# A change to a kernel

A Trainium2 kernel in raw Bass. Each change is traced through the code before it is run; then its result is given, and at the end why.

## The inputs

From the reference program:

~~~python
kernel_name = 'mk_conv_attn_hybrid_d4_conv_nchw128_r2_2c6f0f'
~~~

The reference program's inputs, by name, type and shape:

~~~text
x: float32 [8, 64, 32, 32]
L0_conv_w_theta: float32 [32, 64]
L0_conv_w_phi: float32 [32, 64]
L0_conv_w_g: float32 [32, 64]
L0_conv_w_last: float32 [64, 32]
L1_conv_w_d: float32 [64, 64, 9]
L1_conv_b_d: float32 [64]
L1_conv_w_u: float32 [64, 64, 9]
L1_conv_b_u: float32 [64]
L1_conv_w_r: float32 [64, 64, 9]
L1_conv_b_r: float32 [64]
L1_conv_w_l: float32 [64, 64, 9]
L1_conv_b_l: float32 [64]
L2_attn_Wq: float32 [512, 64]
L2_attn_Wk: float32 [512, 64]
L2_attn_Wv: float32 [512, 64]
L2_attn_Wu: float32 [64, 512]
L2_attn_bu: float32 [64]
L2_ffn_sigma: float32 [16]
L2_ffn_phi: float32 [2048, 16]
L2_ffn_M_u: float32 [4, 3, 64, 64]
L2_ffn_M_phi_plus: float32 [4, 16, 64, 64]
L2_ffn_M_phi_minus: float32 [4, 16, 64, 64]
L2_ffn_log_weights: float32 [4]
L2_ffn_gumbel: float32 [4]
L3_attn_Wq: float32 [64, 64]
L3_attn_bq: float32 [64]
L3_attn_Wk: float32 [64, 64]
L3_attn_bk: float32 [64]
L3_attn_Wv: float32 [64, 64]
L3_attn_bv: float32 [64]
L3_attn_Wo: float32 [64, 64]
L3_attn_bo: float32 [64]
L3_ffn_gate_w: float32 [32, 64]
L3_ffn_gate_b: float32 [32]
L3_ffn_weight1: float32 [32, 65, 256]
L3_ffn_weight2: float32 [32, 257, 64]
~~~

## The kernel

This version passes the check below. Parts that the changes do not touch are left out, as marked.

~~~python
import numpy as np
from contextlib import ExitStack
import concourse.bass as bass
from concourse import mybir
from concourse.alu_op_type import AluOpType as ALU
F32 = mybir.dt.float32
BF16 = mybir.dt.bfloat16
F16 = mybir.dt.float16
ACT = mybir.ActivationFunctionType
AX = mybir.AxisListType
ds = bass.ds
B, C, H, W = 8, 64, 32, 32
T = H * W
P = 2 * C
G = B // 2
HALF = (slice(0, C), slice(C, P))
BANK = 512
TAPS = 9
PAIRS = W // 2
# ... lines 20 to 25 stand in the diff
    def sb(name, shape, dt=F32):
        return ctx.enter_context(nc.sbuf_tensor(name, shape, dt))
    def pb(name, shape, dt=F32):
        return ctx.enter_context(nc.psum_tensor(name, shape, dt))
    def sem(name):
        return nc.alloc_semaphore(name=name)
    return sb, pb, sem
def setup_stage(nc, m, ins):
    WARM = 24
    with ExitStack() as ctx:
        sb, pb, sem = open_pools(nc, ctx)
        w_in, ident_ok, zeroed, const_ok, warm = sem("w_in"), sem("ident_ok"), sem("pads_zeroed"), sem("const_ok"), sem("warmed")
        warm_ps = pb("warm_ps", [P, P])
        with nc.Block() as block:
            def load_x(eng, p):
                for q in range(2):
                    eng.dma_start(m.x[HALF[p], 2 * q:2 * q + 2, :], ins["x"][4 * q + p:4 * q + 4:2].rearrange("g c h w -> c g (h w)")).then_inc(m.x_in[q], 16)
            @block.sync
            def _(sp):
                sp.dma_start(m.w_proj[2 * CB:3 * CB, :], ins["L0_conv_w_g"]).then_inc(w_in, 16)
                sp.dma_start(m.w_last[:, :], ins["L0_conv_w_last"]).then_inc(w_in, 16)
                load_x(sp, 0)
            @block.scalar
            def _(act):
                act.dma_start(m.w_proj[0:CB, :], ins["L0_conv_w_theta"]).then_inc(w_in, 16)
                act.dma_start(m.w_proj[CB:2 * CB, :], ins["L0_conv_w_phi"]).then_inc(w_in, 16)
                load_x(act, 1)
                act.wait_ge(w_in, 64)
            @block.tensor
            def _(pe):
                pe.wait_ge(ident_ok, 1)
                for n in range(WARM):
                    mm = nc.tensor.matmul(warm_ps[:, :], m.ident[:, :], m.ident[:, :], start=True, stop=True)
                mm.then_inc(warm, 1)
            @block.gpsimd
            def _(pool):
                nc.gpsimd.memset(m.ident[:, :], 0.0).then_inc(zeroed, 1)
                nc.gpsimd.memset(m.average[:, :], 0.0).then_inc(zeroed, 1)
                pool.wait_ge(zeroed, 2)
                nc.gpsimd.affine_select(out=m.ident[:, :], in_=m.ident[:, :], compare_op=ALU.not_equal, fill=1.0,
                                        base=0, pattern=[[-1, P]], channel_multiplier=1).then_inc(ident_ok, 1)
                pool.wait_ge(ident_ok, 1)
                for p in range(2):
                    nc.gpsimd.memset(m.average[HALF[p], p * C:(p + 1) * C], 1.0 / C).then_inc(const_ok, 1)
            @block.vector
            def _(dve):
# ... lines 72 to 76 left out
                nc.vector.tensor_tensor(m.centre[:, :], m.ident[:, :], m.average[:, :], ALU.subtract)
                nc.vector.tensor_copy(m.ident_bf[:, :], m.ident[:, :])
CB = C // 2
QUAD = 4
NQ = B // QUAD
def nonlocal_stage(nc, m, extra):
    NB = T // P
# ... lines 84 to 88 left out
    with ExitStack() as ctx:
        sb, pb, sem = open_pools(nc, ctx)
# ... lines 91 to 93 left out
        vt = scratch[:, 2 * NQ * T:2 * NQ * T + NB * B * CB].rearrange("p (k b c) -> p k b c", k=NB, b=B)
# ... lines 95 to 98 left out
        last = sb("nl_last", [P, QUAD, C])
# ... lines 100 to 126 left out
        with nc.Block() as block:
            @block.gpsimd
            def _(pool):
                nc.gpsimd.memset(proj[:, :, :, :], 0.0).then_inc(cleared, 1)
                nc.gpsimd.memset(last[:, :, :], 0.0).then_inc(cleared, 1)
# ... lines 132 to 144 left out
                for par in range(2):
                    for p in range(2):
                        nc.gpsimd.tensor_copy(
                            m.rows[HALF[par], :, p::2, PADP:PADP + PAIRS].rearrange("c h g q -> c g h q"),
# ... lines 149 to 151 left out
            def _(pe):
                for p in range(2):
                    mm = nc.tensor.matmul(ps[2][HALF[p], 0:3 * CB], m.w_proj[:, :], m.ident[0:3 * CB, 0:3 * CB], start=True, stop=True)
                mm.then_inc(wt_ok, 1)
                for im in range(QUAD):
                    mm = nc.tensor.matmul(ps[3][rows_of(im), 0:C], m.w_last[:, :], m.ident[0:C, 0:C], start=True, stop=True)
# ... lines 158 to 178 left out
                def score(s):
                    q, k, pair = s // (2 * NB), s // 2 % NB, s % 2
# ... lines 181 to 189 left out
                    for j, im in enumerate((2 * pair, 2 * pair + 1)):
# ... lines 191 to 200 left out
                def score_t(u):
                    q, c, k = u // (NH * NB), u // NB % NH, u % NB
                    out = [ring[(2 * u + im // 2) % 3][:, (im % 2) * BANK:(im % 2 + 1) * BANK] for im in range(QUAD)]
                    def shifted(pair, start):
                        for im in (2 * pair, 2 * pair + 1):
# ... lines 206 to 242 left out
                def output(w, pair):
                    pe.wait_ge(y_c, w + 1)
                    use_out()
                    for im in (2 * pair, 2 * pair + 1):
                        for par in range(2):
                            mm = nc.tensor.matmul(o_ps[HALF[par], (im % 2) * BANK // 2:(im % 2 + 1) * BANK // 2], last[:, im, :], heads[w % 2][:, par::2],
                                                  start=True, stop=True)
                    mm.then_inc(o_ok, 1)
                def turn_scale(w):
# ... lines 252 to 254 left out
                    for k in range(NB // NH):
                        mm = nc.tensor.matmul(o_ps[:, k * P:(k + 1) * P], wide[:, q, c * NB // NH + k, :, :].rearrange("p i c -> p (i c)"), m.ident[:, :],
# ... lines 257 to 285 left out
            def _(act):
                act.wait_ge(lt_ok, 1)
                act.wait_ge(cleared, 4)
                for im in range(QUAD):
                    nc.scalar.copy(last[rows_of(im), im, :], ps[3][rows_of(im), 0:C]).then_inc(lt_c, 1)
                act.wait_ge(q_ok, 1)
                nc.scalar.copy(theta[0], ps[0][:, :]).then_inc(q_act, 1)
                act.wait_ge(q_act, 1)
                nc.scalar.copy(theta_b[HALF[1], 0, :], theta[0][HALF[0], :]).then_inc(q_act, 1)
                act.wait_ge(q_ok, 3)
                nc.scalar.copy(theta[1], ps[2][:, :]).then_inc(q_act, 1)
                for n in range(ROWS):
                    s, j = n // 2, n % 2
                    q, k, im = n // (NB * QUAD), n // QUAD % NB, n % QUAD
                    if n == 2:
                        act.wait_ge(v_ok, 1)
                        nc.scalar.copy(vt[:, :, 0:QUAD, :].rearrange("p k (g a) c -> p k g (a c)", g=2), ps[2][:, :].rearrange("p (g k c) -> p k g c", g=2, k=NB)).then_inc(v_c, 1)
# ... lines 303 to 307 left out
                for j in range(2 * UNITS):
                    u, pair = j // 2, j % 2
                    act.wait_ge(t_ok, j + 1)
                    if u >= 2 and pair == 0:
                        act.wait_ge(a_ok, u - 1)
                    nc.scalar.activation(probs_t[u % 2][:, 2 * pair:2 * pair + 2, :].rearrange("p a n -> p (a n)"), ring[j % 3][:, :], ACT.Exp).then_inc(p_ok, 1)
            @block.vector
            def _(dve):
# ... lines 316 to 328 left out
                def cut(q):
# ... lines 330 to 332 left out
                    nc.vector.tensor_tensor(rest[:, q, :, :], nmax[:, q, :, :], pieces[:, q, :, :, 0], ALU.subtract).then_inc(cut_step, 1)
# ... lines 334 to 336 left out
                    nc.vector.tensor_tensor(pieces[:, q, :, :, 2], rest[:, q, :, :], pieces[:, q, :, :, 1], ALU.subtract).then_inc(cut_ok, 1)
# ... lines 338 to 343 left out
                for n in range(ROWS):
                    s, j = n // 2, n % 2
                    q, k, im = n // (NB * QUAD), n // QUAD % NB, n % QUAD
                    if n == 2:
                        dve.wait_ge(v_ok, 2)
                        nc.vector.tensor_copy(vt[:, :, QUAD:B, :].rearrange("p k (g a) c -> p k g (a c)", g=2), ps[3][:, :].rearrange("p (g k c) -> p k g c", g=2, k=NB)).then_inc(v_c, 1)
# ... lines 350 to 361 left out
                scale(1)
                uses = 0
                def use_out():
                    nonlocal uses
                    uses += 1
                    dve.wait_ge(o_ok, uses)
                def take_shift(c):
                    use_out()
                    nc.vector.tensor_copy(shift_t[1][:, c * BANK:(c + 1) * BANK], o_ps).then_inc(turn_c, 1)
                    dve.wait_ge(turn_c, c + 2)
                    dve.sem_inc(o_c, 1)
                def take_scale(w):
                    use_out()
                    nc.vector.tensor_copy(scale_t[w % 2][:, :], o_ps).then_inc(o_c, 1)
                def take_heads(w):
                    dve.wait_ge(a_ok, NB * (w + 1))
                    if w >= 2:
                        dve.wait_ge(o_ok, first_out[w - 2] + 1)
                    dve.wait_ge(o_c, scale_use[w])
                    nc.vector.tensor_tensor(heads[w % 2][:, :], y_ps, scale_t[w % 2][:, :], ALU.mult).then_inc(y_c, 1)
                def add(w, pair):
                    q, c = w // NH, w % NH
                    use_out()
                    dst = m.rows[:, c * H // NH:(c + 1) * H // NH, QUAD * q + 2 * pair:QUAD * q + 2 * pair + 2, PADP:PADP + PAIRS]
                    nc.vector.tensor_tensor(dst, o_ps.rearrange("p (b h q) -> p h b q", b=2, h=H // NH), dst, ALU.add).then_inc(o_c, 1)
                dve.wait_ge(placed, 4)
                scale_use, first_out = [], []
                for w in range(GROUPS_Y):
                    if w:
                        first_out.append(uses + 1)
                        add(w - 1, 0)
                        add(w - 1, 1)
                    if w == 0:
                        take_shift(0)
                    take_scale(w)
                    scale_use.append(uses)
                    if w == 0:
                        take_shift(1)
                    take_heads(w)
                add(GROUPS_Y - 1, 0)
                add(GROUPS_Y - 1, 1)
            extra(block)
def conv_passes(nc, m, lines, first, tag, extra, beside=None):
    LINES = H
# ... lines 406 to 418 stand in the diff
            return n if n <= FWD else 2 * FWD - n
        def taps_of(n):
            return first if n <= FWD else first + 1
        with nc.Block() as block:
            @block.tensor
            def _(pe):
                if beside is not None:
                    beside.tensor_first(pe)
                for n in range(1, FWD + BWD + 1):
                    odd = n % 2
# ... lines 429 to 444 stand in the diff
                        beside.tensor(pe, n)
            @block.vector
            def _(dve):
                for k in range(2):
                    nc.vector.memset(high[k][:, :, :], 0.0).then_inc(padded, 1)
                    nc.vector.memset(low[k][:, :, :], 0.0).then_inc(padded, 1)
                dve.wait_ge(padded, 4)
# ... lines 452 to 474 stand in the diff
            def _(act):
# ... lines 476 to 498 stand in the diff
        return self.grid[:, ds(pair * 2 + par, 1), :, PADP:PADP + PAIRS].rearrange("p l b q -> p (l b) q")
    def fetch(self, copy, dst, pair, par):
        return copy(dst, self.at(pair, par))
    refetch = fetch
    def keep(self, copy, line, pair, par):
# ... lines 504 to 509 stand in the diff
        return self.cols[:, ds(pair * 2 + par, 1), :, PADP:PADP + PAIRS].rearrange("p l b q -> p (l b) q")
    def column(self, pair, par, hp):
        return self.rows[HALF[par], hp::2, :, ds(PADP + pair, 1)].rearrange("c r b a -> c b (r a)")
    def token(self, pair, par, hp, p):
        x = self.x[HALF[p], :, :].rearrange("c g (r a w) -> c g r a w", a=2, w=W)
        return x[:, :, :, hp, ds(pair * 2 + par, 1)].rearrange("c g r w -> c g (r w)")
    def fetch(self, copy, dst, pair, par):
        for hp in range(2):
            last = copy(dst[HALF[hp], :, :], self.column(pair, par, hp))
        return last
    def refetch(self, copy, dst, pair, par):
        return copy(dst, self.at(pair, par))
# ... lines 522 to 531 stand in the diff
        def others(block, saved, n):
            weights.stores(block)
            spectral_mixing(nc, m, block, mixing_step, weights)
        conv_passes(nc, m, RowLines(m), 0, "v", others, weights)
def horizontal_passes(nc, m):
    lines = ColumnLines(m)
    def ends(block, saved, n):
        @block.gpsimd
        def _(pool):
            for hp in range(2):
                for p in range(2):
                    src = m.rows[HALF[0], hp::2, p::2, PADP:PADP + 1].rearrange("c r g a -> c g (r a)")
                    nc.gpsimd.tensor_copy(lines.token(0, 0, hp, p), src)
            pool.wait_ge(saved, n)
            lines.store(nc.gpsimd.tensor_copy, lines.at(W // 2 - 1, 1), W // 2 - 1, 1)
    conv_passes(nc, m, lines, 2, "h", ends)
def layernorm_stage(nc, m, out_piece, tag, extra=None, by_token=None):
    N = G * T // BANK
    TP = BANK // P
    AHEAD = 3
    with ExitStack() as ctx:
        sb, pb, sem = open_pools(nc, ctx)
        square = [sb(f"square{tag}{k}", [P, 2 * TP, C]) for k in range(2)]
        var, dev, inv = (sb(f"{n}{tag}", [P, N, 2 * TP]) for n in ("var", "dev", "inv"))
        scaled = [sb(f"scaled{tag}{k}", [P, 2 * TP, C]) for k in range(2)] if by_token is None else None
        centred = [pb(f"centred{tag}{k}", [P, 2 * TP, C]) for k in range(AHEAD + 1)]
        back = [pb(f"back{tag}{k}", [P, BANK]) for k in range(2)]
        cen_ok, sq_ok, var_ok, dev_ok, inv_ok, scaled_ok, back_ok, out_ok = (sem(n + tag) for n in (
            "centred_ready", "square_ready", "var_ready", "dev_ready", "inv_ready", "scaled_ready", "turned_back", "normed_ready"))
        def scaled_piece(u):
            return scaled[u % 2][:, :, :] if by_token is None else by_token(u)
        with nc.Block() as block:
            @block.tensor
            def _(pe):
                def centre(u):
                    if u > AHEAD:
                        pe.wait_ge(scaled_ok, u - AHEAD)
                    for j in range(TP):
                        mm = nc.tensor.matmul(centred[u % (AHEAD + 1)][:, 2 * j:2 * j + 2, :].rearrange("p a c -> p (a c)"),
                                              m.x_flat[:, u * BANK + j * P:u * BANK + (j + 1) * P], m.centre[:, :], start=True, stop=True)
                    mm.then_inc(cen_ok, 1)
                for u in range(AHEAD):
                    centre(u)
                for u in range(N):
                    if u + AHEAD < N:
                        centre(u + AHEAD)
                    pe.wait_ge(scaled_ok, u + 1)
                    if u >= 2:
                        pe.wait_ge(out_ok, u - 1)
                    for j in range(TP):
                        mm = nc.tensor.transpose(back[u % 2][:, j * P:(j + 1) * P], scaled_piece(u)[:, 2 * j:2 * j + 2, :].rearrange("p a c -> p (a c)"), m.ident[:, :])
                    mm.then_inc(back_ok, 1)
            @block.scalar
            def _(act):
                for u in range(N + AHEAD):
                    if u < N:
                        act.wait_ge(cen_ok, u + 1)
                        if u >= 2:
                            act.wait_ge(var_ok, u - 1)
                        nc.scalar.activation(square[u % 2][:, :, :], centred[u % (AHEAD + 1)][:, :, :], ACT.Square).then_inc(sq_ok, 1)
                    if 1 <= u <= N:
                        act.wait_ge(var_ok, u)
                        nc.scalar.activation(dev[:, u - 1, :], var[:, u - 1, :], ACT.Sqrt, bias=m.eps[:, 0:1], scale=1.0 / C).then_inc(dev_ok, 1)
                    if u >= AHEAD:
                        act.wait_ge(back_ok, u - AHEAD + 1)
                        nc.scalar.copy(out_piece(u - AHEAD), back[(u - AHEAD) % 2][:, :].rearrange("p (c n) -> p c n", n=P)).then_inc(out_ok, 1)
            @block.vector
            def _(dve):
                for u in range(N + 1):
                    if u < N:
                        dve.wait_ge(sq_ok, u + 1)
                        nc.vector.tensor_reduce(var[:, u, :], square[u % 2][:, :, :], axis=AX.X, op=ALU.add).then_inc(var_ok, 1)
                    if u:
# ... lines 605 to 609 left out
                        nc.vector.tensor_tensor(scaled_piece(u - 1), centred[(u - 1) % (AHEAD + 1)][:, :, :],
# ... lines 611 to 660 left out
def window_attention_stage(nc, m, phi_rows):
# ... lines 662 to 666 left out
    with ExitStack() as ctx:
        sb, pb, sem = open_pools(nc, ctx)
        queries = sb("queries", [P, 2, NW, HP, SUB])
        xt = [sb(f"win_xt{k}", [P, 4, P]) for k in range(RING)]
        before = sb("win_before", [WINDOW, P])
# ... lines 672 to 682 left out
        (padded, q_ok, q_act, q_dve, s_ok, cleared, sub_ok, p_ok, pt_ok, pt_act, pt_dve, z_ok, max_ok, sum_ok, inv_ok, n_ok,
         zt_c, o_ok, o_c) = (sem("w_" + n) for n in (
             "padded", "queries", "queries_act", "queries_dve", "scores", "before_cleared", "shifted", "probs", "probs_turned", "pt_act", "pt_dve",
             "heads", "max", "sum", "inv", "normed", "heads_taken", "out", "added"))
# ... lines 687 to 694 left out
        with nc.Block() as block:
# ... lines 696 to 711 left out
            def _(pool):
                nc.gpsimd.memset(before[:, :], 0.0).then_inc(cleared, 1)
                nc.gpsimd.memset(probs[:, :, KEYS:C], 0.0).then_inc(padded, 1)
# ... lines 715 to 722 left out
            def _(pe):
# ... lines 724 to 731 left out
                def scores(i):
# ... lines 733 to 740 left out
                    for p in range(2):
                        for jj in range(2):
                            for high in range(2):
                                for c in range(2):
                                    for r in range(2):
                                        j = 4 * high + 2 * jj + c
                                        mm = nc.tensor.matmul(scored[HALF[c], r, 4 * p + 2 * jj + high, :], queries[HALF[r], p, j, :, :].rearrange("p h n -> p (h n)"),
                                                              image(p, r)[HALF[r], i, j * SUB:j * SUB + KEYS], start=False, stop=True, skip_group_check=True)
                    mm.then_inc(s_ok, 1)
                def turn_probs(i):
# ... lines 751 to 754 left out
                    else:
                        pe.wait_ge(padded, 1)
                    for r in range(2):
                        for p in range(2):
                            for jj in range(2):
                                v = 8 * r + 4 * p + 2 * jj
                                mm = nc.tensor.transpose(t_ps[:, r, p, jj, :], probs[:, v:v + 2, :].rearrange("p a n -> p (a n)"), m.ident[:, :])
# ... lines 762 to 769 left out
                def attend(i):
# ... lines 771 to 775 left out
                    for p in range(2):
                        for t in range(4):
                            for high in range(2):
                                rows = slice(high * C, high * C + KEYS)
                                for r in range(2):
                                    mm = nc.tensor.matmul(z_ps[HALF[r], high, p, t, :, :].rearrange("p h n -> p (h n)"), xt[i % RING][rows, t, p * C:(p + 1) * C],
# ... lines 782 to 832 left out
            def _(dve):
# ... lines 834 to 841 left out
                def shift(i):
# ... lines 843 to 845 left out
                    for r in range(2):
                        some = slice(r * NT // 2, (r + 1) * NT // 2)
                        nc.vector.tensor_tensor(shifted[:, some, :], scored[:, r, :, :], rmax[:, some].to_broadcast([P, NT // 2, KEYS]), ALU.subtract).then_inc(sub_ok, 1)
                def sums(i):
# ... lines 850 to 852 left out
                    nc.vector.tensor_reduce(rsum[:, :], probs[:, :, 0:KEYS], axis=AX.X, op=ALU.add).then_inc(sum_ok, 1)
# ... lines 854 to 858 left out
                def add(i):
                    dve.wait_ge(o_ok, i + 1)
                    x = m.x_flat[:, i * CHUNK:(i + 1) * CHUNK]
                    nc.vector.scalar_tensor_tensor(out=x, in0=o_ps, scalar=m.win_bias[:, 0:1], in1=x, op0=ALU.add, op1=ALU.add).then_inc(o_c, 1)
                def body(i):
                    if loops(i, 1):
                        largest(i + 1)
                    if loops(i, -1):
                        add(i - 1)
# ... lines 868 to 881 left out
                add(LAST)
# ... lines 883 to 903 left out
def spectral_stage(nc, m):
# ... lines 905 to 909 left out
    with ExitStack() as ctx:
        sb, pb, sem = open_pools(nc, ctx)
# ... lines 912 to 922 left out
        (u_ok, apart_ok, ar_set, zero, ut_ok, ut_hi, ut_c, p_ok, p_c, ar_ok, mix_ok, o_c) = (sem("st_" + n) for n in (
            "u", "apart", "taps_stacked", "zeroed", "ut", "ut_high", "ut_taken", "shared", "shared_taken", "ar_done", "mixed", "added"))
# ... lines 925 to 930 left out
        def turned(g, part):
            bank = t_ps[:, :] if g or part == 0 else o_ps[:, part - 1, :, :].rearrange("p b n -> p (b n)")
            n = len(PARTS[part])
            return bank[:, 0:n * SPAN].rearrange("p (i a b c) -> p b i a c", i=n, a=2, b=2)
# ... lines 935 to 943 left out
        with nc.Block() as block:
# ... lines 945 to 955 left out
            def _(pool):
                for g in range(G):
# ... lines 958 to 961 left out
                    nc.gpsimd.tensor_tensor(du[:, ::-1], source[:, 0:SPAN], source[:, SPAN:2 * SPAN], ALU.subtract).then_inc(u_ok, 1)
# ... lines 963 to 979 left out
            def _(pe):
                def turn(g, part):
# ... lines 982 to 984 left out
                    for n, s in enumerate(PARTS[part]):
                        for par in range(2):
                            src = u if s < SPANS else du
                            first = (SPAN * (SPANS - 1 - s) if s < SPANS else 0) + 1 - par
                            mm = nc.tensor.transpose(turned(g, part)[:, :, n, par, :], src[:, first:first + SPAN - 1:2], m.ident[:, :])
                    mm.then_inc(ut_ok, 1)
                def product(out, g, j, b, s, table, lo, first, last):
                    for n, (hu, hf) in enumerate(PRODUCTS):
                        for a in range(2):
                            mm = nc.tensor.matmul(out[HALF[a], :, :], ut[g % 2][:, hu, b, s, a, :],
                                                  table[:, hf, 2 * j:2 * j + 2, lo + 1 - a:lo + 1 - a + SPAN],
                                                  start=first and n == 0, stop=last and n == len(PRODUCTS) - 1, skip_group_check=True)
# ... lines 997 to 1039 left out
                def autoregressive(g):
# ... lines 1041 to 1046 left out
                    for late in range(2):
                        for seg, (lo, cnt) in enumerate(SEGMENTS):
                            for par in range(2):
                                first = (0 if late else AR - 1) + lo + par
                                bank = (lo // (T // 2), par)
                                mm = nc.tensor.matmul(out_of(lo, cnt, par), ar[:, SCALES - 1 - seg, late, :],
                                                      apart[:, :, first:first + cnt - 1:2], start=bank not in opened, stop=False, skip_group_check=True)
                                opened.add(bank)
# ... lines 1055 to 1083 left out
            def _(act):
                def take_high(g, part):
                    act.wait_ge(ut_ok, len(PARTS) * g + part + 1)
                    nc.scalar.copy(tokens(g, 0, part), turned(g, part)).then_inc(ut_hi, 1)
                for later in parts_at(0, -1):
                    take_high(*later)
                for g in range(G):
                    for j in range(KP):
                        for later in parts_at(g, j):
                            take_high(*later)
                        for b in range(2):
# ... lines 1095 to 1097 left out
                            for r in range(2):
                                act.wait_ge(y_ok[r], done + 1)
                                nc.scalar.copy(sums[:, :, b, summed(r)], y_ps[r][:, :, :]).then_inc(y_c[r], 1)
# ... lines 1101 to 1103 left out
                            nc.scalar.copy(shared[done % 2][:, :, :], p_ps[:, :, :]).then_inc(p_c, 1)
            @block.vector
            def _(dve):
                def take_low(g, part):
                    dve.wait_ge(ut_hi, len(PARTS) * g + part + 1)
                    nc.vector.tensor_tensor(tokens(g, 1, part), turned(g, part), tokens(g, 0, part), ALU.subtract).then_inc(ut_c, 1)
                for later in parts_at(0, -1):
                    take_low(*later)
                for g in range(G):
                    for j in range(KP):
                        for later in parts_at(g, j):
                            take_low(*later)
                        for b in range(2):
# ... lines 1117 to 1120 left out
                            for r, op in ((2, ALU.add), (3, ALU.subtract)):
# ... lines 1122 to 1124 left out
                    for b in range(2):
                        for par in range(2):
                            x = m.x[HALF[b], g, par::2].rearrange("c (h n) -> c h n", h=2)
                            last = nc.vector.tensor_tensor(x, o_ps[HALF[par], :, b, :], x, ALU.add)
                    last.then_inc(o_c, 1)
# ... lines 1130 to 1134 left out
def linear_attention_stage(nc, m, ins):
# ... lines 1136 to 1139 left out
    with ExitStack() as ctx:
        sb, pb, sem = open_pools(nc, ctx)
# ... lines 1142 to 1151 left out
        (kv_ok, kv_c, ke_ok, mn_ok, phi_ok, s_ok, s_c, ksum, q_ok, qe_ok, pq_ok, v_ok, d_ok, h_ok, t_ok, t_c, o_ok, o_c, ones_ok) = (
            sem("l_" + n) for n in ("kv", "kv_taken", "key_exp", "key_min", "phi_k", "sums", "sums_masked", "key_sums", "q", "q_exp", "phi_q", "heads",
                                    "den", "normed", "turned", "turned_taken", "out", "added", "ones"))
        def tiles(u):
            return range(u * HT4, (u + 1) * HT4)
        with nc.Block() as block:
# ... lines 1158 to 1161 left out
            def _(pe):
# ... lines 1163 to 1191 left out
                for g in range(G):
# ... lines 1193 to 1203 left out
                    for n, half in enumerate(HALVES):
# ... lines 1205 to 1207 left out
                        for t in range(HT4):
                            mm = nc.tensor.transpose(s_ps[half][:, t * P:(t + 1) * P], heads[:, half * HT4 + t, :], m.ident[:, :])
# ... lines 1210 to 1222 left out
            def _(act):
# ... lines 1224 to 1237 left out
                for g in range(G):
                    if g + 1 < G:
                        exp_queries(g + 1)
                    for n, half in enumerate(HALVES):
# ... lines 1242 to 1244 left out
                        nc.scalar.copy(heads_t[:, half * BANK:(half + 1) * BANK], s_ps[half][:, :]).then_inc(t_c, 1)
# ... lines 1246 to 1248 left out
            def _(dve):
                def take_keys(u):
# ... lines 1251 to 1253 left out
                    nc.vector.tensor_tensor(kv[u % 2][:, :, 0:2 * P], big[u % 2][:, :, :],
                                            m.lin_rows[:, :, :].rearrange("p a (b c) -> p b (a c)", b=1).to_broadcast([P, HT4, 2 * P]), ALU.add).then_inc(kv_c, 1)
                def phi_keys(u):
                    dve.wait_ge(mn_ok, u + 1)
                    nc.vector.scalar_tensor_tensor(out=kv[u % 2][:, :, 0:P], in0=kv[u % 2][:, :, 0:P], scalar=0.0, in1=key_e[u % 2][:, :, :],
                                                   op0=ALU.max, op1=ALU.add).then_inc(phi_ok, 1)
# ... lines 1260 to 1263 left out
                def phi_queries(g):
                    dve.wait_ge(qe_ok, 2 * g + 2)
                    nc.vector.scalar_tensor_tensor(out=q_e[g % 2][:, :], in0=q_e[g % 2][:, :], scalar=1.0, in1=q_r[g % 2][:, :],
                                                   op0=ALU.min, op1=ALU.add).then_inc(pq_ok, 1)
# ... lines 1268 to 1276 left out
                for g in range(G):
                    for n, half in enumerate(HALVES):
                        part = inv[:, half * HT4:(half + 1) * HT4, :]
                        dve.wait_ge(v_ok, 2 * g + n + 1)
                        nc.vector.tensor_scalar(part, big[half][:, :, P:P + NH], m.eps[:, 0:1], None, ALU.add).then_inc(d_ok, 1)
# ... lines 1282 to 1291 left out
                    for n, c in enumerate(HALVES):
                        dve.wait_ge(o_ok, 2 * g + n + 1)
                        x = m.x_flat[:, g * T + c * BANK:g * T + (c + 1) * BANK]
                        nc.vector.scalar_tensor_tensor(out=x, in0=big[0][:, 2 * c:2 * c + 2, :].rearrange("p a c -> p (a c)"), scalar=m.lin_bias[:, 1:2], in1=x,
                                                       op0=ALU.add, op1=ALU.add).then_inc(o_c, 1)
# ... lines 1297 to 1303 left out
QUADS = B // 4
def expert_stage(nc, m, ins, out):
    with ExitStack() as ctx:
        sb, pb, sem = open_pools(nc, ctx)
# ... lines 1308 to 1317 left out
        hidden_t = sb("ex_hidden_t", [P, GROUPS, HT, STRIPS, B])
        made = sb("ex_made", [C, B, EXPERTS])
# ... lines 1320 to 1332 left out
        (g_t, g_c, zeroed, l_ok, x_t, x_c, lg_ok, mx_ok, e_ok, step, keep_ok, k_t, k_c, p_ok, p_c, h_ok, h_c, ht_ok, ht_c, m_ok, m_c, s_t, s_c, o_c, done, b_c) = (
            sem("e_" + n) for n in ("gate_turned", "gate_taken", "zeroed", "logits", "x_turned", "x_taken", "lg", "max", "exp", "step", "kept", "kept_turned",
                                    "kept_taken", "pooled", "pooled_taken", "hidden", "gelu", "hidden_turned", "hidden_taken", "made", "made_taken", "spread_turned", "spread", "added", "stored", "b2"))
        with nc.Block() as block:
            @block.sync
            def _(sp):
# ... lines 1339 to 1342 left out
                sp.wait_ge(done, 16 * B)
# ... lines 1344 to 1351 left out
            def _(pe):
                for p in range(2):
                    mm = nc.tensor.transpose(a_ps[0:C, p * EXPERTS:(p + 1) * EXPERTS], (m.gate, m.ex_b2)[p][:, :], m.ident[0:EXPERTS, 0:EXPERTS])
                mm.then_inc(g_t, 1)
                for n in range(G * 2):
# ... lines 1357 to 1366 left out
                    for t in range(4):
                        mm = nc.tensor.transpose(t_ps[n % 2][:, t * P:(t + 1) * P], m.normed[:, g * 8 + half * 4 + t, :], m.ident[:, :])
                    mm.then_inc(x_t, 1)
                pe.wait_ge(x_c, 2 * G)
                for q in range(QUADS):
                    pe.wait_ge(keep_ok, q + 1)
                    for half in range(2):
                        if q:
                            pe.wait_ge(k_c, half + 1)
                        for t in range(4):
                            tile = half * 4 + t
                            mm = nc.tensor.transpose(t_ps[half][:, t * P:(t + 1) * P], kept[q][:, tile * P:(tile + 1) * P], m.ident[:, :])
# ... lines 1379 to 1384 left out
                pe.wait_ge(p_c, B)
# ... lines 1386 to 1392 left out
                for n in range(GROUPS // 2):
# ... lines 1394 to 1396 left out
                    for k in range(4):
                        mm = nc.tensor.transpose(t_ps[n % 2][:, k * P:(k + 1) * P], hidden[:, 2 * n + k // 2, (k % 2) * P:(k % 2 + 1) * P], m.ident[:, :])
                    mm.then_inc(ht_ok, 1)
                pe.wait_ge(ht_c, GROUPS // 2)
                for e in range(0, EXPERTS, 2):
                    for t in range(HT):
                        for p in range(2):
                            mm = nc.tensor.matmul(b_ps[HALF[p], e // 2 * B:(e // 2 + 1) * B], m.ex_w2[:, e + p, t, :],
# ... lines 1405 to 1407 left out
                for q in range(QUADS):
                    mm = nc.tensor.transpose(a_ps[:, q * C:(q + 1) * C], made[:, 4 * q:4 * q + 4, :].rearrange("c b e -> c (b e)"), m.ident[0:C, 0:C])
                mm.then_inc(s_t, 1)
                pe.wait_ge(s_c, B // 2)
                pe.wait_ge(s_ca, B // 2)
# ... lines 1413 to 1419 left out
            def _(act):
# ... lines 1421 to 1424 left out
                for n in range(2 * G):
# ... lines 1426 to 1429 left out
                    nc.scalar.copy(xt[:, g, half * 4:half * 4 + 4, :], t_ps[n % 2][:, :].rearrange("p (t c) -> p t c", c=P)).then_inc(x_c, 1)
                for q in range(QUADS):
                    for half in range(2):
                        act.wait_ge(k_t, 2 * q + half + 1)
                        nc.scalar.copy(kept_t[q][:, half * 4:half * 4 + 4, :], t_ps[half][:, :].rearrange("p (t c) -> p t c", c=P)).then_inc(k_c, 1)
# ... lines 1435 to 1440 left out
                for b in range(B):
                    if b % 4 >= 2:
                        rows = slice((b % 4) * EXPERTS, (b % 4 + 1) * EXPERTS)
                        nc.scalar.copy(spread[rows, b // 2, (b % 2) * C:(b % 2 + 1) * C], a_ps[rows, (b // 4) * C:(b // 4 + 1) * C]).then_inc(s_ca, 1)
            @block.vector
            def _(dve):
# ... lines 1447 to 1451 left out
                for q in range(QUADS):
# ... lines 1453 to 1455 left out
                    nc.vector.tensor_tensor(stat[:, q, 0:1], stat[:, q, 0:1], m.gate_b[:, 0:1], ALU.subtract).then_inc(lg_ok, 1)
                    dve.wait_ge(lg_ok, 2 * q + 2)
                    nc.vector.tensor_tensor(stat[:, q, 3:4], stat[:, q, 0:1], m.gate_b[:, 0:1], ALU.add).then_inc(mx_ok, 1)
                n = 0
                for q in range(QUADS):
# ... lines 1461 to 1470 left out
                    nc.vector.tensor_tensor(kept[q][:, :], probs[q][:, :], kept[q][:, :], ALU.subtract).then_inc(keep_ok, 1)
# ... lines 1472 to 1477 left out
                for n in range(GROUPS // 2):
                    dve.wait_ge(ht_ok, n + 1)
                    nc.vector.tensor_copy(hidden_t[:, 2 * n:2 * n + 2, :, :, :].rearrange("p q t e b -> p (q t) e b"),
                                          t_ps[n % 2][:, :].rearrange("p (k e b) -> p k e b", k=4, e=STRIPS)[:, :, :, 0:B]).then_inc(ht_c, 1)
                dve.wait_ge(m_ok, 1)
                for p in range(2):
                    nc.vector.tensor_tensor(made[:, :, p::2].rearrange("c b e -> c e b"), b_ps[HALF[p], 0:B * EXPERTS // 2].rearrange("c (e b) -> c e b", b=B),
                                            b2_t[:, p::2].to_broadcast([C, EXPERTS // 2, B]), ALU.add).then_inc(m_c, 1)
                dve.wait_ge(s_t, 1)
                for b in range(B):
# ... lines 1488 to 1490 left out
                for n, (g, c) in enumerate(ORDER):
                    dve.wait_ge(o_ok[g % 2], n // 2 + 1)
                    x = m.x_flat[:, g * T + c * BANK:g * T + (c + 1) * BANK]
                    nc.vector.tensor_tensor(x, out_ps[n % len(out_ps)][:, :], x, ALU.add).then_inc(o_c, 1)
# ... lines 1495 to 1503 left out
def raw_weights(nc, ctx):
    sb, pb, sem = open_pools(nc, ctx)
    raw = RawWeights()
    raw.conv = sb("conv_raw", [P, 2, C * TAPS])
# ... lines 1508 to 1513 left out
def weight_loads(m, raw, ins, sp):
# ... lines 1515 to 1520 left out
    for n, name in enumerate(("d", "u", "r", "l")):
        load(raw.conv[HALF[n // 2], n % 2, :], ins["L1_conv_w_" + name].rearrange("o i k -> o (i k)"))
        for p in range(2):
            load(m.conv_bias[HALF[p], n:n + 1], column("L1_conv_b_" + name))
# ... lines 1525 to 1550 left out
class LateWeights:
    def __init__(self, nc, m, raw, phi_rows, ctx):
        sb, pb, sem = open_pools(nc, ctx)
        self.nc, self.m, self.raw, self.phi_rows = nc, m, raw, phi_rows
        self.padded = sb("conv_padded", [C, 4, TAPS + 2, C])
# ... lines 1556 to 1559 left out
        self.both = sb("phi_both", [FILTERS, NEAR])
# ... lines 1561 to 1573 left out
    def pad_taps(self, n):
        return self.nc.scalar.copy(self.padded[:, n, 1:TAPS + 1, :], self.raw.conv[HALF[n // 2], n % 2, :].rearrange("o (i k) -> o k i", k=TAPS))
    def take_taps(self, n):
        return self.nc.scalar.copy(self.m.taps_hi[:, n, :, :], self.turned[:, :, :, :].rearrange("p s a c -> p s (a c)"))
    def rest_of_taps(self, dve, n):
        dve.wait_ge(self.taken, n + 1)
        self.nc.vector.tensor_tensor(self.m.taps_lo[:, n, :, :], self.turned[:, :, :, :].rearrange("p s a c -> p s (a c)"),
                                     self.m.taps_hi[:, n, :, :], ALU.subtract).then_inc(self.low_taken, 1)
    def turn_taps(self, n, some):
        for s in some:
            for po in range(2):
                first = 2 * s - po + 1
                mm = self.nc.tensor.transpose(self.turned[:, s, po, :], self.padded[:, n, first:first + 2, :].rearrange("o t i -> o (t i)"), self.m.ident[0:C, 0:C])
# ... lines 1587 to 1597 left out
    def tensor(self, pe, n):
        nc, m, raw = self.nc, self.m, self.raw
        if n in (1, 2):
            for k in range(4 * (n - 1), 4 * n):
                mm = nc.tensor.transpose(self.phi_ps[:, k * P:(k + 1) * P], raw.phi[:, k, :], m.ident[:, :])
            if n == 2:
                mm.then_inc(self.phi_ok, 1)
        if n in (3, 4):
            for h in range(4 * (n - 3), 4 * (n - 2)):
                mm = nc.tensor.transpose(self.wut_ps[0:C, h, :], raw.wu[:, h * C:(h + 1) * C], m.ident[0:C, 0:C])
# ... lines 1608 to 1663 left out
    def vector_first(self, dve):
        nc = self.nc
        for edge in (0, TAPS + 1):
            nc.vector.memset(self.padded[:, :, edge, :], 0.0).then_inc(self.edges, 1)
# ... lines 1668 to 1671 left out
    def vector(self, dve, n):
# ... lines 1673 to 1676 left out
        if n == 1:
            nc.vector.tensor_tensor(raw.logits[:, :], raw.logits[:, :], raw.gumbel[:, :], ALU.add).then_inc(self.step, 1)
# ... lines 1679 to 1698 left out
        if n == 8:
            dve.wait_ge(self.row_ok, 2)
            nc.vector.tensor_tensor(self.phi_t[:, 1, SPAN:SPAN + NEAR], self.phi_n[:, 0:NEAR], self.phi_t[:, 0, SPAN:SPAN + NEAR], ALU.subtract).then_inc(self.row_ok, 1)
        if n == 9:
# ... lines 1703 to 1705 left out
            nc.vector.tensor_scalar(self.diag[:, :], m.ident[0:FILTERS, 0:FILTERS], size[:, 3:4], None, ALU.mult).then_inc(self.diag_ok, 1)
# ... lines 1707 to 1734 left out
    def masks(self, pool):
# ... lines 1736 to 1752 left out
        for n in range(NW):
            nc.gpsimd.tensor_copy(m.win_mask[:, n * KEYS:(n + 1) * KEYS], mask[:, :])
            nc.gpsimd.tensor_copy(m.win_rows[:, n * SUB:(n + 1) * SUB], m.ident[0:SUB, 0:SUB])
    def both_parts(self, pool):
        nc, both, phi_t, far = self.nc, self.both, self.phi_t, slice(SPAN + NEAR, PHI_ROW)
        pool.wait_ge(self.pstep, 6)
        nc.gpsimd.tensor_tensor(both[:, :], self.phi_n[:, 0:NEAR], self.phi_n[:, SPAN:T], ALU.add).then_inc(self.both_ok, 1)
# ... lines 1760 to 1762 left out
        nc.gpsimd.tensor_tensor(phi_t[:, 1, far], both[:, :], phi_t[:, 0, far], ALU.subtract).then_inc(self.both_ok, 1)
def spectral_mixing(nc, m, block, step, weights):
    @block.gpsimd
    def _(pool):
# ... lines 1767 to 1776 left out
        link(nc.gpsimd.tensor_scalar(free, pick, -1.0, 1.0, ALU.mult, ALU.add))
# ... lines 1778 to 1780 left out
        link(nc.gpsimd.tensor_tensor(pick, pick, m.soft[:, :], ALU.subtract))
        link(nc.gpsimd.tensor_tensor(shares[:, 0, :], pick, m.soft[:, :], ALU.add))
# ... lines 1783 to 1785 left out
        for i in range(SCALES):
# ... lines 1787 to 1789 left out
            if i:
                link(nc.gpsimd.tensor_tensor(m.ar[:, i, :], m.ar[:, i, :], m.ar[:, i - 1, :], ALU.add))
        pool.wait_ge(m.mats_in, 64)
        for sign, mats in ((0, m.plus), (1, m.minus)):
            for i in range(SCALES):
                by_filter = mats[:, i, :].rearrange("p (k e) -> p k e", e=C)
                link(nc.gpsimd.tensor_tensor(by_filter, by_filter, gains[:, sign, i, :].to_broadcast([P, FILTERS, C]), ALU.mult))
                if i:
                    link(nc.gpsimd.tensor_tensor(mats[:, i, :], mats[:, i, :], mats[:, i - 1, :], ALU.add))
        for i in range(SCALES):
            for par, op in ((0, ALU.add), (1, ALU.subtract)):
# ... lines 1801 to 1817 left out
def hybrid_program(nc, ins, out):
    with ExitStack() as whole:
        sb, pb, sem = open_pools(nc, whole)
# ... lines 1821 to 1823 left out
        m.ident, m.ident_bf = sb("ident", [P, P]), sb("ident_bf", [P, P], BF16)
# ... lines 1825 to 1836 left out
        with nc.cleanup_on_exit(), ExitStack() as ctx:
            sb, pb, sem = open_pools(nc, ctx)
            m.rows, m.cols = sb("rows", [P, H, B, ROWP]), sb("cols", [P, W, B, ROWP])
            m.taps_hi, m.taps_lo = sb("taps_hi", [P, 4, SHIFTS, P], F16), sb("taps_lo", [P, 4, SHIFTS, P], BF16)
            m.conv_bias = sb("conv_bias", [P, 4])
# ... lines 1842 to 1882 left out
def kernel(**inputs):
# ... lines 1884 to 1891 left out
    out = nc.dram_tensor("out_0", (B, C, H, W), F32, kind="ExternalOutput").ap()
# ... lines 1893 to 1895 left out
~~~

## The check

Each version is built for the chip and then run in the instruction-level simulator with its race detector on. The run must end, and the outputs must be finite and agree with the reference within bounds. A version can fail by a data race, a semaphore race, a deadlock, NaN or inf, wrong values, a read of memory that it has not written, or a refusal by the build. The simulator fills memory that was never written with NaN and refuses most reads of bytes that still belong to an earlier tile.

## Change 1, to the kernel above

~~~diff
--- before.py
+++ after.py
@@ -20,6 +20,7 @@
 PADP = 2
 ROWP = PAIRS + 2 * PADP
 SHIFTS = 2 * PADP + 1
+AHEAD = 3
 class Memory:
     pass
 def open_pools(nc, ctx):
@@ -406,13 +407,13 @@
     FWD, BWD = LINES - 1, LINES - 2
     with ExitStack() as ctx:
         sb, pb, sem = open_pools(nc, ctx)
-        conv = [pb(f"conv{tag}{k}", [P, BANK])[:, 0:B * PAIRS].rearrange("p (b q) -> p b q", q=PAIRS) for k in range(2)]
-        running = [sb(f"running{tag}{k}", [P, B, PAIRS]) for k in range(2)]
+        banks = [pb(f"conv{tag}{k}", [P, 2, B, PAIRS]) for k in range(2)]
+        conv, running = [bank[:, 0, :, :] for bank in banks], [bank[:, 1, :, :] for bank in banks]
         high = [sb(f"running_hi{tag}{k}", [P, B, ROWP], F16) for k in range(2)]
         low = [sb(f"running_lo{tag}{k}", [P, B, ROWP], BF16) for k in range(2)]
-        added = [sb(f"added{tag}{k}", [P, B, PAIRS]) for k in range(2)]
-        fetch_ok, line_ok, high_ok, low_ok, conv_ok, saved, padded = (sem(n + tag) for n in (
-            "line_fetched", "line_ready", "line_high", "line_low", "conv_ready", "line_saved", "running_padded"))
+        added = [sb(f"added{tag}{k}", [P, B, PAIRS]) for k in range(AHEAD)]
+        fetch_ok, line_ok, high_ok, low_ok, conv_ok, saved, parted, padded = (sem(n + tag) for n in (
+            "line_fetched", "line_ready", "line_high", "line_low", "conv_ready", "line_saved", "line_part_saved", "running_padded"))
         def inner(tile):
             return tile[:, :, PADP:PADP + PAIRS]
         def line_of(n):
@@ -429,16 +430,16 @@
                     pe.wait_ge(fetch_ok, n)
                     if n > 1:
                         pe.wait_ge(line_ok, n - 1)
-                    nc.tensor.matmul(conv[odd][:, :, :], m.ident[:, :], added[odd][:, :, :], start=True, stop=False)
+                    nc.tensor.matmul(conv[odd], m.ident[:, :], added[n % AHEAD][:, :, :], start=True, stop=False)
                     if beside is not None:
                         beside.taps_ready(pe, n, FWD)
                     pe.wait_ge(high_ok, n)
                     for s in range(SHIFTS):
                         for table in (m.taps_hi, m.taps_lo):
-                            nc.tensor.matmul(conv[odd][:, :, :], table[:, taps_of(n), s, :], high[1 - odd][:, :, s:s + PAIRS], start=False, stop=False)
+                            nc.tensor.matmul(conv[odd], table[:, taps_of(n), s, :], high[1 - odd][:, :, s:s + PAIRS], start=False, stop=False)
                     pe.wait_ge(low_ok, n)
                     for s in range(SHIFTS):
-                        mm = nc.tensor.matmul(conv[odd][:, :, :], m.taps_hi[:, taps_of(n), s, :], low[1 - odd][:, :, s:s + PAIRS],
+                        mm = nc.tensor.matmul(conv[odd], m.taps_hi[:, taps_of(n), s, :], low[1 - odd][:, :, s:s + PAIRS],
                                               start=False, stop=(s == SHIFTS - 1))
                     mm.then_inc(conv_ok, 1)
                     if beside is not None:
@@ -452,23 +453,27 @@
                 def rest(n):
                     dve.wait_ge(line_ok, n + 1)
                     dve.wait_ge(high_ok, n + 1)
-                    nc.vector.tensor_tensor(inner(low[n % 2]), running[n % 2][:, :, :], inner(high[n % 2]), ALU.subtract).then_inc(low_ok, 1)
-                lines.fetch(nc.vector.tensor_copy, running[0][:, :, :], 0, 0).then_inc(line_ok, 1)
+                    nc.vector.tensor_tensor(inner(low[n % 2]), running[n % 2], inner(high[n % 2]), ALU.subtract).then_inc(low_ok, 1)
+                lines.fetch(nc.vector.tensor_copy, running[0], 0, 0).then_inc(line_ok, 1)
                 dve.wait_ge(line_ok, 1)
-                nc.vector.tensor_copy(inner(high[0]), running[0][:, :, :]).then_inc(high_ok, 1)
+                nc.vector.tensor_copy(inner(high[0]), running[0]).then_inc(high_ok, 1)
                 rest(0)
                 if beside is not None:
                     beside.vector_first(dve)
                 for n in range(1, FWD + BWD + 1):
                     odd, wn = n % 2, taps_of(n)
                     dve.wait_ge(conv_ok, n)
-                    nc.vector.scalar_tensor_tensor(out=inner(high[odd]), in0=conv[odd][:, :, :], scalar=m.conv_bias[:, wn:wn + 1],
-                                                   in1=added[odd][:, :, :], op0=ALU.add, op1=ALU.max).then_inc(high_ok, 1)
+                    nc.vector.scalar_tensor_tensor(out=inner(high[odd]), in0=conv[odd], scalar=m.conv_bias[:, wn:wn + 1],
+                                                   in1=added[n % AHEAD][:, :, :], op0=ALU.add, op1=ALU.max).then_inc(high_ok, 1)
                     if n > 1:
                         dve.wait_ge(saved, n - 1)
-                    nc.vector.scalar_tensor_tensor(out=running[odd][:, :, :], in0=conv[odd][:, :, :], scalar=m.conv_bias[:, wn:wn + 1],
-                                                   in1=added[odd][:, :, :], op0=ALU.add, op1=ALU.max).then_inc(line_ok, 1)
+                    if lines.parts and n > FWD + 2:
+                        dve.wait_ge(parted, n - FWD - 2)
+                    nc.vector.scalar_tensor_tensor(out=running[odd], in0=conv[odd], scalar=m.conv_bias[:, wn:wn + 1],
+                                                   in1=added[n % AHEAD][:, :, :], op0=ALU.add, op1=ALU.max).then_inc(line_ok, 1)
                     rest(n)
+                    if lines.parts and n > FWD:
+                        lines.store_part(nc.vector.tensor_copy, running[n % 2], line_of(n) // 2, line_of(n) % 2).then_inc(parted, 1)
                     if beside is not None:
                         beside.vector(dve, n)
             @block.scalar
@@ -476,23 +481,29 @@
                 act.sem_inc(saved, 1)
                 def fetch(n):
                     back, line = n > FWD, line_of(n)
-                    (lines.refetch if back else lines.fetch)(nc.scalar.copy, added[n % 2][:, :, :], line // 2, line % 2).then_inc(fetch_ok, 1)
+                    (lines.refetch if back else lines.fetch)(nc.scalar.copy, added[n % AHEAD][:, :, :], line // 2, line % 2).then_inc(fetch_ok, 1)
                 if beside is not None:
                     beside.scalar_first(act)
-                fetch(1)
-                fetch(2)
+                for n in range(1, AHEAD + 1):
+                    fetch(n)
+                fetched = AHEAD
                 for n in range(1, FWD + BWD + 1):
                     line = line_of(n)
                     act.wait_ge(line_ok, n + 1)
-                    (lines.store if n > FWD else lines.keep)(nc.scalar.copy, running[n % 2][:, :, :], line // 2, line % 2).then_inc(saved, 1)
+                    (lines.store if n > FWD else lines.keep)(nc.scalar.copy, running[n % 2], line // 2, line % 2).then_inc(saved, 1)
                     if n in (FWD - 1, FWD):
                         act.wait_ge(saved, n + 1)
-                    if n + 2 <= FWD + BWD:
-                        fetch(n + 2)
+                    last = n + AHEAD
+                    if FWD - 2 <= n < FWD:
+                        last = n + AHEAD - 1
+                    for k in range(fetched + 1, min(last, FWD + BWD) + 1):
+                        fetch(k)
+                    fetched = max(fetched, last)
                     if beside is not None:
                         beside.scalar(act, n)
             extra(block, saved, FWD + 1)
 class RowLines:
+    parts = False
     def __init__(self, m):
         self.grid = m.rows
     def at(self, pair, par):
@@ -504,6 +515,7 @@
         return copy(self.at(pair, par), line)
     store = keep
 class ColumnLines:
+    parts = True
     def __init__(self, m):
         self.rows, self.cols, self.x = m.rows, m.cols, m.x
     def at(self, pair, par):
@@ -522,10 +534,11 @@
     def keep(self, copy, line, pair, par):
         return copy(self.at(pair, par), line)
     def store(self, copy, line, pair, par):
-        for hp in range(2):
-            for p in range(2):
-                last = copy(self.token(pair, par, hp, p), line[HALF[hp], p::2, :])
+        for hp, p in ((0, 0), (0, 1), (1, 0)):
+            last = copy(self.token(pair, par, hp, p), line[HALF[hp], p::2, :])
         return last
+    def store_part(self, copy, line, pair, par):
+        return copy(self.token(pair, par, 1, 1), line[HALF[1], 1::2, :])
 def vertical_passes(nc, m, raw, phi_rows, mixing_step):
     with ExitStack() as ctx:
         weights = LateWeights(nc, m, raw, phi_rows, ctx)
~~~

### Trace

1. Hunks in order.
 - `AHEAD = 3` becomes a module constant; `layernorm_stage` keeps its own local `AHEAD = 3`.
 - `conv_passes` buffers: `banks[k]` is a PSUM tile [P, 2, 8, 16] fp32 (1 KiB per partition). `conv[k]` is its first half and `running[k]` its second, so `running` leaves SBUF. `added` grows from 2 to 3 slots. Semaphore `parted` is new.
 - Tensor block: `added[n % AHEAD]`, and `conv[odd]` without slices.
 - Vector block: the same renames, a wait on `parted`, and a new `lines.store_part(...)` for n > FWD.
 - Scalar block: three fetches ahead, with a `fetched` counter and an exception near the turn.
 - `RowLines.parts = False`, `ColumnLines.parts = True`.
 - `ColumnLines.store` drops from four (hp, p) pairs to three; `store_part` writes (1, 1).

2. Loop numbers. LINES = 32, so FWD = 31, BWD = 30, and n runs 1..61. `line_of(n)` is n up to 31 and 62 - n after: n = 32 gives 30, n = 61 gives 1. Line 0 starts in `running[0]`; line 31 is the last forward line.

3. Is each fetch issued exactly once? Before the loop: 1, 2, 3. n = 1 fetches 4, and n = 28 fetches 31. n = 29 has last = 31, so nothing. n = 30 has last = 32, so 32. n = 31 has last = 34, so 33 and 34. n = 32 fetches 35, and n = 58 fetches 61. From n = 59 the `min` gives an empty range. That is 61 fetches in order, so the PE's `pe.wait_ge(fetch_ok, n)` keeps its meaning.

4. Can a backward fetch read a line before it is kept? fetch(32) reads line 30, at n = 30, after `act.wait_ge(saved, n + 1)`. `saved` starts at 1 by `act.sem_inc(saved, 1)`, so 31 means keep 30 has completed. fetch(33) and fetch(34) read lines 29 and 28, at n = 31 behind saved >= 32. The exception in `last` prevents fetch(32) from running at n = 29; nothing is read early.

5. Is a slot of `added` overwritten too soon? fetch(n + 3) writes slot n % 3. ACT has passed `act.wait_ge(line_ok, n + 1)`, raised by the second DVE read of `added[n % AHEAD]`; the PE read came before, through `conv_ok`. At n = 31, fetch(33) goes to slot 0 (line 30's user finished) and fetch(34) to slot 1 (user 31 finished). At n = 30, fetch(32) goes to slot 2, whose user was 29. The ring holds.

6. Operand legality. `running` outputs are fp32, so the 4-byte PSUM write rule is met. `scalar_tensor_tensor` has `conv` in PSUM and `added` in SBUF; `rest` has `running` in PSUM and `high` in SBUF: one PSUM tensor input each. The Pool call in `ends` passes `lines.at(W // 2 - 1, 1)`, which is `cols` in SBUF, so GpSimd does not touch PSUM. The Trainium skill says that a starting matmul clears bits and not data, so the `running` half keeps its values while `conv` is restarted. No refusal follows from these lines.

7. Does the DVE overwrite `running` before its readers are done? At n it waits `saved` >= n - 1, which covers ACT's store n - 2. For columns at n = 34 it waits `parted` >= 1, which is the part store of n = 32, same parity. At n = 61 it waits for 28, the part of n = 59. Byte overwrites are ordered.

8. Bank sharing. Can the PE write a bank while another engine reads it? Matmul n + 1 writes `conv[(n + 1) % 2]`, the bank that also holds `running` of n - 1. The PE waits fetch_ok >= n + 1, line_ok >= n, and has earlier passed low_ok >= n. With AHEAD = 3, fetch(n + 1) is issued in ACT's iteration n - 2, so fetch_ok no longer implies that ACT's store n - 1 has finished. Nothing printed orders that ACT read against the identity matmul. The bytes are disjoint; in time, `rest(n - 1)` and five matmuls stand between them. Likewise `rest(n)` on DVE and the store on ACT read one bank upon the same `line_ok`. The Trainium skill's PSUM page counts same bank and quadrant as a collision even for two reads. Whether the check reports collisions between disjoint bytes, or between reads, is not settled by the lines. This remains a possible B.

9. Who writes every token of `m.x` after the horizontal pass? For n = 32..61 (lines 30..1), ACT writes (0,0), (0,1), (1,0), and DVE writes (1,1) by `if lines.parts and n > FWD`. Line 0 is written by Pool in `ends`, whose own loop covers hp and p in full. Line 31 is kept at n = 31 into `cols` and left to Pool: `lines.store(nc.gpsimd.tensor_copy, lines.at(W // 2 - 1, 1), W // 2 - 1, 1)`.

10. That Pool call uses the changed `store`, whose loop is now `for hp, p in ((0, 0), (0, 1), (1, 0))`. Does a `store_part` cover (1, 1) for line 31? DVE's call needs n > 31, and its first line is 30. `ends` is printed in full, lies outside the diff, and has no `store_part`. So `token(15, 1, 1, 1)`, meaning `x[HALF[1], :, ...]` at w = 31 on the odd rows, is not written: 64 channels × 4 images × 16 rows.

11. What stands there? `load_x` filled all of `m.x` in setup, so the bytes are initialised and finite, which excludes NaN and an unwritten read. They hold an old value of x without the non-local result and the directional convolutions. The next reader of x takes that column, and the later mixing and attention stages spread it. Every schedule gives this result.

12. Other new accesses. The part writes and ACT's writes to x differ in (hp, p), and Pool's columns 0 and 31 differ from 1..30, so they do not overlap. `RowLines` has parts False, so `parted` stays unused there. No wait lacks its increment, and no deadlock appears.

13. Weighing. The missing quadrant of column 31 is certain and finite: wrong values. The shared PSUM bank would be met earlier if the check flags it, but that depends on timing and on how collisions are judged. The forecast is wrong values, with a bank conflict as the chief rival.

Verdict before the run: it gives wrong values (chance of passing: 4 in 100).

### Result

The version failed with a data race.

~~~text
PsumBankConflict: PSUM bank conflict (core 0): DVE READ(convv1) and the earlier Activation READ(convv1) both use PSUM bank 7, partitions 0-31, and nothing orders them: the earlier instruction is Activation instruction #146 and engine DVE is only synchronized with Activation instructions through #143.
Prior Instruction I-3463 : ACT TensorCopy wait:S[line_readyv]>=2 out=[dt.float32@rows_set+162:[[5120, 128], [20, 8], [1, 16]]] in=[dt.float32@convv1_set+128:[[256, 128], [1, 128]]]  update:S[line_savedv]++1
Current Instruction I-2987 : DVE TensorTensor wait:S[line_highv]>=2 out=[dt.bfloat16@running_lov1_set+2:[[160, 128], [20, 8], [1, 16]]] in=[dt.float32@convv1_set+128:[[256, 128], [1, 128]], dt.float16@running_hiv1_set+2:[[160, 128], [20, 8], [1, 16]]] op=AluOpType.subtract  update:S[line_lowv]++1
~~~

## Trying a fix

Step 8 found it: in `convv1`, bank 7, I-3463 (ACT's `keep` at n = 1) and I-2987 (DVE's `rest(1)`) lack mutual order. Returning `running` to SBUF and whole-bank `conv` spares cross-engine waits. Step 10's missing line-31 quarter needs Pool's `store_part`.

~~~diff
--- before.py
+++ after.py
@@ -408,6 +408,6 @@
     with ExitStack() as ctx:
         sb, pb, sem = open_pools(nc, ctx)
-        banks = [pb(f"conv{tag}{k}", [P, 2, B, PAIRS]) for k in range(2)]
-        conv, running = [bank[:, 0, :, :] for bank in banks], [bank[:, 1, :, :] for bank in banks]
+        conv = [pb(f"conv{tag}{k}", [P, BANK])[:, 0:B * PAIRS].rearrange("p (b q) -> p b q", q=PAIRS) for k in range(2)]
+        running = [sb(f"running{tag}{k}", [P, B, PAIRS])[:, :, :] for k in range(2)]
         high = [sb(f"running_hi{tag}{k}", [P, B, ROWP], F16) for k in range(2)]
         low = [sb(f"running_lo{tag}{k}", [P, B, ROWP], BF16) for k in range(2)]
@@ -558,4 +558,5 @@
             pool.wait_ge(saved, n)
             lines.store(nc.gpsimd.tensor_copy, lines.at(W // 2 - 1, 1), W // 2 - 1, 1)
+            lines.store_part(nc.gpsimd.tensor_copy, lines.at(W // 2 - 1, 1), W // 2 - 1, 1)
     conv_passes(nc, m, lines, 2, "h", ends)
 def layernorm_stage(nc, m, out_piece, tag, extra=None, by_token=None):
~~~

ACT no longer touches the convolution banks; PE and DVE keep their order through `conv_ok` and `line_ok`. Three `added` slots and the divided store remain, and Pool now writes all four parts of line 31. Against the first kernel, SBUF grows by one 512-byte slot per partition, a small space risk. The three-deep fetches follow the order recounted in steps 3 to 5, and `parted` guards reuse of `running`. A pass is likely. Chance of passing: 90 in 100.

The patched version passed the check.

The run confirms that the bank conflict is gone and that Pool's added call is accepted; the patched version was not run on a chip. The patch cures the fault with no new wait. It gives up the PSUM place of `running`, but keeps the three `added` slots and the divided store. Neither the whole-bank `conv` nor the `store_part` call in `ends` was tested alone.

## Why change 1 failed

The rule is by bank and quadrant, not by byte: accesses from two engines need an order between them, reads included. The message applies it, and the Trainium skill's PSUM page agrees. Before the change `running` lay in SBUF, so its readers met no bank.

That page measured a ScalarE read with a VectorE read raising `PSUM_COLLISION` on 20 of 20 executes; a run on a chip would be harmed wherever the two reads overlap.

The code holds a second fault. A store divided between two calls needs both at every caller, and `ends` had only `lines.store` for line 31. One part of that column then kept an old, finite value, which a comparison with the reference can show and a race detector cannot.

The trace in hindsight. Step 8 had the exact pair, `rest(n)` on DVE and the store on ACT "upon the same `line_ok`", then left it open with "is not settled by the lines". The page it cited counts read against read in one bank and quadrant, disjoint columns included, and the check runs with its race detector on, which was reason enough to expect the report. Step 13 went wrong with "depends on timing": an unordered pair is the fault, whatever the timing, and this one lies in the vertical pass at n = 1, long before column 31.

Steps 9 to 11 are sound on the code, and the patched version adds the call that they find missing; the wrong values that they forecast were not seen in a run. Step 8's other pair, the identity matmul against ACT's earlier store, was also a true gap. No message names it, and the patched version removes it, since ACT's store there reads SBUF.

To carry over. When a buffer moves from SBUF into PSUM, list every engine that touches its bank, reads included, and require an order, direct or through another engine, between each two accesses from different engines that share a quadrant of it. Two such readers released by one semaphore, with nothing else to order them, are already a conflict.
